# A change to a kernel

A Trainium2 kernel in raw Bass. Each change is traced through the code before it is run; then its result is given, and at the end why.

## The inputs

From the reference program:

~~~python
kernel_name = 'mk_lm_tower_d4_tok_ids512_r4_46eee4'
~~~

The reference program's inputs, by name, type and shape:

~~~text
x: int32 [2, 1024]
L0_tok_feature_table: float32 [121, 37]
L0_tok_special_embed: float32 [4, 128]
L0_tok_W1: float32 [37, 64]
L0_tok_b1: float32 [64]
L0_tok_W2: float32 [64, 128]
L0_tok_b2: float32 [128]
L0_attn_Wq: float32 [128, 128]
L0_attn_bq: float32 [128]
L0_attn_Wk: float32 [128, 128]
L0_attn_bk: float32 [128]
L0_attn_Wv: float32 [128, 128]
L0_attn_bv: float32 [128]
L0_ffn_fc1_w: float32 [512, 128]
L0_ffn_fc1_b: float32 [512]
L0_ffn_fc2_w: float32 [64, 512]
L0_ffn_fc2_b: float32 [64]
L1_attn_w_attn: float32 [128, 1544]
L1_attn_w_proj: float32 [512, 128]
L1_ffn_ln_g: float32 [128]
L1_ffn_ln_b: float32 [128]
L1_ffn_w_r: float32 [8, 128]
L1_ffn_b_r: float32 [8]
L1_ffn_W1: float32 [8, 128, 512]
L1_ffn_b1: float32 [8, 512]
L1_ffn_W2: float32 [8, 512, 128]
L1_ffn_b2: float32 [8, 128]
L2_attn_w_qkv: float32 [384, 128]
L2_attn_w_proj: float32 [128, 128]
L2_attn_b_proj: float32 [128]
L2_ffn_pos_w: float32 [128, 1, 3]
L2_ffn_pos_b: float32 [128]
L2_ffn_qkv_w: float32 [384, 128]
L2_ffn_qkv_b: float32 [384]
L2_ffn_wo_w: float32 [128, 128]
L2_ffn_wo_b: float32 [128]
L3_attn_Lambda_re: float32 [64]
L3_attn_Lambda_im: float32 [64]
L3_attn_B: float32 [64, 128, 2]
L3_attn_C: float32 [128, 64, 2]
L3_attn_D: float32 [128]
L3_attn_log_step: float32 [64]
L3_ffn_gate_w: float32 [128, 16]
L3_ffn_gate_b: float32 [16]
L3_ffn_shared_w1: float32 [128, 192]
L3_ffn_shared_b1: float32 [192]
L3_ffn_shared_w2: float32 [96, 128]
L3_ffn_shared_b2: float32 [128]
L3_ffn_shared_act: float32 [5]
L3_ffn_expert_w1: float32 [16, 128, 192]
L3_ffn_expert_b1: float32 [16, 192]
L3_ffn_expert_w2: float32 [16, 96, 128]
L3_ffn_expert_b2: float32 [16, 128]
L3_ffn_expert_act: float32 [16, 5]
~~~

## The kernel

This version passes the check below. Parts that the changes do not touch are left out, as marked.

~~~python
from contextlib import ExitStack
import numpy as np
import concourse.bass as bass
from concourse import mybir
F32 = mybir.dt.float32
I32 = mybir.dt.int32
ACT = mybir.ActivationFunctionType
ALU = mybir.AluOpType
AX = mybir.AxisListType
P = 128
D = 128
B = 2
S = 1024
N = B * S
TILES = N // P
CH = S // P
BF16 = mybir.dt.bfloat16
VOC = 121
EPS = 1e-5
BANK = 512
# ... lines 21 to 23 left out
    def sem(name):
        m.signals.append(nc.alloc_semaphore(prefix + name))
        return m.signals[-1]
# ... lines 27 to 69 left out
SCORE_UNITS = 10
SCORES = [("near", 0, 0), ("near", 1, 0), ("mid", 1, 0), ("near", 2, 0), ("far", 2, 0), ("far", 2, 1),
# ... lines 72 to 76 left out
def layernorm(nc, m, name, src, dst, dstT, gain=None, shift=None, loaded=None, fetch=None, pad=None):
    with ExitStack() as ctx:
        stats = ctx.enter_context(nc.sbuf_tensor(f"{name}_stats", [P, TILES, 6], F32))
        small = ctx.enter_context(nc.sbuf_tensor(f"{name}_small", [P, 8, TILES], F32))
        ps = ctx.enter_context(nc.psum_tensor(f"{name}_ps", [P, 4, BANK], F32))
        sem = signals(nc, m, f"{name}_")
        chain, var_ready, rstd_ready, normed, turned = (sem(x) for x in ("chain", "var_ready", "rstd_ready", "normed", "turned"))
        mean, rstd = small[:, 0, :], small[:, 1, :]
# ... lines 85 to 88 left out
        def _(dve):
            for k, of in enumerate(halves):
# ... lines 91 to 94 left out
                diff, sumsq, var = small[:, 2, of], small[:, 3, of], small[:, 4, of]
# ... lines 96 to 141 left out
def stage_l0_tables(nc, m, w):
    with ExitStack() as ctx:
        def sb(name, shape, dt=F32):
            return ctx.enter_context(nc.sbuf_tensor(f"l0_{name}", shape, dt))
        sem = signals(nc, m, "l0_")
# ... lines 147 to 159 left out
        stats, small = sb("stats", [VOC, 3, 6]), sb("small", [VOC, 5, 3])
        mean, rstd, diff, sumsq, var = (small[:, i, :] for i in range(5))
        ps_a, ps_e, ps_q, ps_k, ps_v, ps_s, ps_f, ps_t = (
# ... lines 163 to 179 left out
        cleared, filled, onehot_in, var_ready, rstd_ready, x_ready = (
            sem(x) for x in ("cleared", "filled", "onehot_in", "var_ready", "rstd_ready", "x_ready"))
# ... lines 182 to 218 left out
        def _(pe):
# ... lines 220 to 267 left out
            pe.matmul(ps_s[:, :], m.interp, m.fc1T[:, :, :].rearrange("p c d -> p (c d)"), start=True, stop=True).then_inc(w1f_ready, 1)
# ... lines 269 to 281 left out
        def _(act):
# ... lines 283 to 304 left out
            act.activation(m.wqkv0[:, :, :].rearrange("p c d -> p (c d)"), ps_t[:, 0:3 * P], ACT.Copy).then_inc(qkv_copied, 1)
# ... lines 306 to 319 left out
            act.activation(m.fc1T[:, :, :].rearrange("p c d -> p (c d)"), ps_t[:, :], ACT.Copy).then_inc(fc1T_in, 1)
# ... lines 321 to 333 left out
        def _(pool):
            pool.memset(special[:, :], 0.0).then_inc(cleared, 1)
            pool.memset(m.neghalf[:, :], -0.5).then_inc(filled, 1)
# ... lines 337 to 342 left out
            pool.wait_ge(var_ready, 1)
            pool.tensor_tensor(rstd[:, 0:1], var[:, 0:1], m.neghalf[0:VOC, 0:1], ALU.pow).then_inc(rstd_ready, 1)
# ... lines 345 to 353 left out
            pool.wait_ge(var_ready, 2)
            pool.tensor_tensor(rstd[:, 1:3], var[:, 1:3], m.neghalf[0:VOC, 0:2], ALU.pow).then_inc(rstd_ready, 1)
        @block.vector
        def _(dve):
# ... lines 358 to 368 left out
            dve.tensor_scalar(v_["turns"], v_["turns"], ROUND, None, ALU.subtract).then_inc(angle_step, 1)
# ... lines 370 to 377 left out
            def moments(of, step, first):
                dve.tensor_tensor(diff[:, of], stats[:, of, 1], stats[:, of, 4], ALU.subtract)
                dve.tensor_tensor(sumsq[:, of], stats[:, of, 2], stats[:, of, 5], ALU.add)
                dve.tensor_tensor(mean[:, of], stats[:, of, 1], stats[:, of, 4], ALU.add).then_inc(step, 1)
# ... lines 382 to 384 left out
                dve.scalar_tensor_tensor(diff[:, of], diff[:, of], 0.25, diff[:, of], ALU.mult, ALU.mult).then_inc(step, 1)
                dve.wait_ge(step, first + 2)
                dve.tensor_tensor(var[:, of], sumsq[:, of], diff[:, of], ALU.add).then_inc(var_ready, 1)
# ... lines 388 to 391 left out
            dve.bn_stats(stats[:, 0, :], emb[:, :]).then_inc(emb_step, 1)
            dve.wait_ge(emb_step, 2)
            moments(slice(0, 1), emb_step, 2)
            dve.wait_ge(rstd_ready, 1)
            dve.tensor_scalar(emb_n[:, :], emb[:, :], mean[:, 0:1], rstd[:, 0:1], ALU.subtract, ALU.mult).then_inc(emb_normed, 1)
# ... lines 397 to 410 left out
            dve.tensor_reduce(mx[:, :], ps_s[0:VOC, 0:B * VOC].rearrange("p (b v) -> p b v", b=B), AX.X, ALU.max).then_inc(max_step, 1)
# ... lines 412 to 434 left out
            dve.wait_ge(rstd_ready, 2)
# ... lines 436 to 438 left out
def stage_l0_ffn(nc, m, w):
    NP = N // 2
    with ExitStack() as ctx:
        def sb(name, shape, dt=F32):
            return ctx.enter_context(nc.sbuf_tensor(f"l0f_{name}", shape, dt))
        sem = signals(nc, m, "l0f_")
# ... lines 445 to 447 left out
        stats, small = sb("stats", [P, TILES, 6]), sb("small", [P, 5, TILES])
        mean, rstd, diff, sumsq, var = (small[:, i, :] for i in range(5))
        ps_s = ctx.enter_context(nc.psum_tensor("l0f_ps_s", [P, 2, BANK], F32))
        ps_h = ctx.enter_context(nc.psum_tensor("l0f_ps_h", [P, 2, BANK], F32))
        ps_c = ctx.enter_context(nc.psum_tensor("l0f_ps_c", [P, 2, BANK], F32))
        ps_o = ctx.enter_context(nc.psum_tensor("l0f_ps_o", [P, 2, BANK], F32))
        pairs_summed, pairs_copied = sem("pairs_summed"), sem("pairs_copied")
        hid_ready, hid_done, out_ready, out_done = (sem(x) for x in ("hid_ready", "hid_done", "out_ready", "out_done"))
        change_ready, change_done, looked = sem("change_ready"), sem("change_done"), sem("looked")
        ssm_step, bbar_ready, bbar_turned, bbar_in = (sem(x) for x in ("ssm_step", "bbar_ready", "bbar_turned", "bbar_in"))
        ln_step, var_ready, rstd_ready, normed, turned = (sem(x) for x in ("ln_step", "var_ready", "rstd_ready", "normed", "turned"))
# ... lines 459 to 465 left out
        def _(pe):
# ... lines 467 to 486 left out
            pe.transpose(ps_s[:, 0, ST:P], ssm.bbar[:, 1, :], m.ident[0:ST, 0:ST]).then_inc(bbar_turned, 1)
# ... lines 488 to 498 left out
            for t in range(TILES):
# ... lines 500 to 506 left out
                if t % 4 == 3:
                    ins.then_inc(out_ready, 1)
            pe.wait_ge(bbar_in, 1)
            for t in range(TILES):
                pe.wait_ge(normed, t + 1)
# ... lines 512 to 518 left out
        def _(act):
            for b in range(B):
                act.wait_ge(pairs_summed, b + 1)
                act.activation(sT[:, b * BANK:(b + 1) * BANK], ps_s[:, b, :], ACT.Copy).then_inc(pairs_copied, 1)
# ... lines 523 to 530 left out
            act.activation(ssm.w2[:, ST:P], ps_s[:, 0, 0:ST], ACT.Copy, scale=-1.0).then_inc(bbar_in, 1)
            act.activation(prime[:, :], m.pid, ACT.Exp, scale=-1.0)
            for g in range(GROUPS):
                act.wait_ge(turned, g + 1)
                act.activation(m.xnT[:, g * BANK:(g + 1) * BANK], turn_banks[g], ACT.Copy).then_inc(xnT_in, 1)
        @block.gpsimd
        def _(pool):
            for k, of in enumerate(halves):
                pool.wait_ge(var_ready, k + 1)
                pool.tensor_tensor(rstd[:, of], var[:, of], m.neghalf[:, of], ALU.pow).then_inc(rstd_ready, 1)
        @block.vector
        def _(dve):
# ... lines 543 to 566 left out
            dve.scalar_tensor_tensor(r.bbar[:, 0, :], r.B[:, :, 0], r.gr, r.tb[:, 0, :], ALU.mult, ALU.subtract).then_inc(bbar_ready, 1)
# ... lines 568 to 591 left out
            def moments(k):
# ... lines 593 to 596 left out
                dve.tensor_tensor(mean[:, of], stats[:, of, 1], stats[:, of, 4], ALU.add).then_inc(ln_step, 1)
# ... lines 598 to 600 left out
                dve.scalar_tensor_tensor(diff[:, of], diff[:, of], 0.25, diff[:, of], ALU.mult, ALU.mult).then_inc(ln_step, 1)
                dve.wait_ge(ln_step, 3 * k + 3)
                dve.tensor_tensor(var[:, of], sumsq[:, of], diff[:, of], ALU.add).then_inc(var_ready, 1)
            def normalise(k):
                dve.wait_ge(rstd_ready, k + 1)
                for t in range(k * CH, (k + 1) * CH):
                    dve.tensor_scalar(m.xn[:, t, :], m.h[:, t, :], mean[:, t:t + 1], rstd[:, t:t + 1],
                                      ALU.subtract, ALU.mult).then_inc(normed, 1)
            for g in range(GROUPS):
                dve.wait_ge(out_ready, g + 1)
                dve.tensor_copy(m.h[:, 4 * g:4 * g + 4, :], ps_o[:, g % 2, :].rearrange("p (t d) -> p t d", t=4)).then_inc(out_done, 1)
# ... lines 612 to 633 left out
SPLIT = 3 * 32
def router(nc, m, r, name, E, wrT, extra):
    G = E + extra
    with ExitStack() as ctx:
        def sb(x, shape, dt=F32):
            return ctx.enter_context(nc.sbuf_tensor(f"{name}_{x}", shape, dt))
        sem = signals(nc, m, f"{name}_")
        lg, left, pick, kept = (sb(x, [P, TILES, E]) for x in ("lg", "left", "pick", "kept"))
# ... lines 642 to 658 left out
        def _(dve):
# ... lines 660 to 684 left out
            link(dve.tensor_tensor(kept[:, :, :], kept[:, :, :], pick[:, :, :], ALU.add))
            dve.wait_ge(exps, 1)
            link(dve.tensor_tensor(r.gates[:, :, 0:E], r.gates[:, :, 0:E], kept[:, :, :], ALU.mult))
# ... lines 688 to 694 left out
        def sb(name, shape, dt=F32):
            return ctx.enter_context(nc.sbuf_tensor(f"l1f_{name}", shape, dt))
# ... lines 697 to 713 left out
TH, TW = 8, 16
def stage_l2_ffn(nc, m, w):
    with ExitStack() as ctx:
        def sb(name, shape, dt=F32):
            return ctx.enter_context(nc.sbuf_tensor(f"t_{name}", shape, dt))
        r = Core()
        r.xc = sb("xc", [P, N])
        r.v = sb("v", [P, TILES, TH, TW + 1])
# ... lines 722 to 725 left out
        sem = signals(nc, m, "t_")
# ... lines 727 to 733 left out
        def pad(pool):
            pool.memset(r.v[:, :, :, TW:TW + 1], 1.0)
# ... lines 736 to 739 left out
            for kind in range(2):
                pool.tensor_copy(r.wpad[:, kind, :, :].rearrange("p g (h x) -> p (g h) x", x=32)[:, :, 0:TW],
                                 m.wqkv3[:, kind, :].rearrange("p (gh d) -> p gh d", d=TW))
                pool.tensor_copy(r.brow[:, kind, :, :].rearrange("p g (h x) -> p (g h) x", x=32)[:, :, 0:TW],
                                 r.qkvb[:, kind * D:(kind + 1) * D].rearrange("p (gh d) -> p gh d", d=TW))
            pool.tensor_scalar(r.posw[:, 1:2], r.posw[:, 1:2], 1.0, None, ALU.add)
        layernorm(nc, m, "ln_l2f", m.h, m.xn, m.xnT, fetch=fetch, pad=pad)
        topk_attend(nc, m, r)
def topk_attend(nc, m, r):
    SC = float(D) ** -0.5
    PAIR, FIRST, AHEAD = 2 * TH, 8, 4
    KEPT = 4
    nc.disable_value_cache = True
    with ExitStack() as ctx:
        def sb(name, shape, dt=F32):
            return ctx.enter_context(nc.sbuf_tensor(f"ta_{name}", shape, dt))
        sem = signals(nc, m, "ta_")
        qT, kT = sb("qT", [P, 2, N]), sb("kT", [P, 2, N])
        vseq = sb("vseq", [P, CH, TH, 2 * TW])
        qz = sb("qz", [P, 2, TH, P])
        top, ntop = sb("top", [P, 2, 2, 8]), sb("ntop", [P, 4])
        left = sb("left", [P, 4, S])
        ex = sb("ex", [P, 4, S])
        exT = [t.rearrange("p (k j q) -> p k j q", j=CH, q=P)[:, k] for t in (sb("exT", [P, 4 * S])[:, :], m.xnT[:, :],
               m.xn[:, :, :].rearrange("p t d -> p (t d)")) for k in range(t.shape[1] // S)]
# ... lines 765 to 768 left out
        ps_s = ctx.enter_context(nc.psum_tensor("ta_ps_s", [P, 2, S], F32))
        ps_t = ctx.enter_context(nc.psum_tensor("ta_ps_t", [P, S], F32))
        ps_o = ctx.enter_context(nc.psum_tensor("ta_ps_o", [P, BANK], F32))
        ps_p = ctx.enter_context(nc.psum_tensor("ta_ps_p", [P, BANK], F32))
        proj_ready, proj_done, q_in, v_in = sem("proj_ready"), sem("proj_done"), sem("q_in"), sem("v_in")
        late_ready, late_done, late_v_ready, late_v_done = sem("late_ready"), sem("late_done"), sem("late_v_ready"), sem("late_v_done")
        max_done = [sem("first_max"), sem("second_max")]
        s_ready, s_free, first_out, left_ready, left_exp, kept, turned, exT_in = (
            sem(x) for x in ("s_ready", "s_free", "first_out", "left_ready", "left_exp", "kept", "turned", "exT_in"))
        acc_out, acc_turned, accT_in, shifted, rden_ready = (
            sem(x) for x in ("acc_out", "acc_turned", "accT_in", "shifted", "rden_ready"))
        values_done, o_ready, o_turned, oT_in, out_ready, out_in, out_used = (
# ... lines 781 to 786 stand in the diff
            at = Core()
            at.pair, at.item0, at.tile0 = pair, pair * PAIR, pair * 2
            at.key0 = [(pair + k) // (PAIRS // B) * S for k in range(2)]
            if not isinstance(pair, int):
                at.item0, at.tile0 = eng.snap(at.item0), eng.snap(at.tile0)
                if eng is nc.tensor:
                    at.key0 = [eng.snap(x) for x in at.key0]
            return at
        def steps(eng, step):
            for i in range(FIRST):
                step(place(eng, 0), i, False)
            with eng.Fori(0, PAIRS - 1) as pair:
                at = place(eng, pair)
                for i in range(FIRST, PAIR + FIRST):
                    step(at, i, False)
            for i in range(FIRST, PAIR + FIRST):
                step(place(eng, PAIRS - 1), i, True)
        def projected(seq, k):
            kind, grp, half = [(0, 0, 0), (1, 0, 0), (1, 0, 1), (0, 1, 0), (1, 1, 0), (1, 1, 1), (0, 0, 1), (0, 1, 1)][k]
            tokens = slice(seq * S + half * BANK, seq * S + (half + 1) * BANK)
            return kind, grp, tokens
        start_banks = [ps_t[:, 0:BANK], ps_t[:, BANK:2 * BANK], ps_o[:, :], ps_p[:, :]]
        @block.tensor
        def _(pe):
            def project(seq, k, bank):
                kind, grp, tokens = projected(seq, k)
                return pe.matmul(bank, r.wpad[:, kind, grp, :], r.xc[:, tokens], start=True, stop=True)
            def logits(at, i, begin=False):
# ... lines 815 to 820 left out
                pe.wait_ge(s_free, n + 1)
                for half in range(2):
                    ins = pe.matmul(ps_s[:, i % 2, half * BANK:(half + 1) * BANK], qz[:, odd, h, :],
                                    kT[:, grp, bass.ds(at.key0[i // PAIR] + half * BANK, BANK)], start=True, stop=True)
                ins.then_inc(s_ready, 1)
            def step(at, i, last):
                h, n = i % TH, at.item0 + i
                if i < FIRST:
                    if i >= 1:
                        pe.wait_ge(late_done, i)
                    project(1, i, ps_p[:, :]).then_inc(late_ready, 1)
                if i >= TH and h == 2:
                    tile = at.tile0 + (i // TH - 1)
                    pe.wait_ge(acc_out, tile + 2)
                    pe.wait_ge(out_used, tile + 1)
                    for grp in range(2):
                        ins = pe.transpose(ps_p[:, grp * P:(grp + 1) * P], acc[:, grp, :], m.ident)
                    ins.then_inc(acc_turned, 1)
                if i >= TH and h == 5:
                    tile = at.tile0 + (i // TH - 1)
                    pe.wait_ge(o_ready, tile + 1)
                    pe.transpose(ps_p[:, 0:P], o[:, :], m.ident).then_inc(o_turned, 1)
                if i >= TH and h == 6:
                    tile = at.tile0 + (i // TH - 1)
                    pe.wait_ge(oT_in, tile + 1)
                    pe.matmul(ps_p[:, 0:P], oT[:, :], m.wo[:, :], start=True, stop=False)
                    pe.matmul(ps_p[:, 0:P], m.one[0:1, :], r.wo_b[:, :], start=False, stop=True).then_inc(out_ready, 1)
# ... lines 848 to 854 stand in the diff
                if i < FIRST and i % 2 == 0:
                    if i >= 2:
                        pe.wait_ge(late_v_done, i // 2)
                    for k in range(2):
                        t, out = slice(S + (i + k) * P, S + (i + k + 1) * P), ps_o[:, (2 + k) * P:(3 + k) * P]
                        ins = pe.matmul(out, r.xc[:, t], m.wqkv3[:, 2, :], start=True, stop=True)
                    ins.then_inc(late_v_ready, 1)
                if i + AHEAD < PAIR or not last:
                    logits(at, i + AHEAD)
                if i < PAIR or not last:
                    if i % PAIR == 0:
                        pe.wait_ge(v_in, at.pair + (i // PAIR + 2))
                    if h % 4 == 3:
                        pe.wait_ge(exT_in, n + 1)
                        if h == 3:
# ... lines 870 to 876 stand in the diff
                        ins.then_inc(values_done, 1)
                if i == FIRST - 1:
                    pe.wait_ge(late_done, FIRST)
            def project_first(k):
                project(0, k, start_banks[k % 4]).then_inc(proj_ready, 1)
            for n in range(4):
                pe.matmul(ps_p[:, n:n + 1], r.brow[0:1, n // 2, n % 2, :], m.one[0:1, 0:1], start=True, stop=True)
            pe.matmul(ps_p[0:1, P:2 * P], r.bv[:, :], m.wo[:, :], start=True, stop=True).then_inc(b_ready, 1)
            spin(pe, m, ps_s[:, 0, 0:BANK], 4)
# ... lines 886 to 897 left out
            for t in range(CH):
                ins = pe.matmul(ps_t[:, t * P:(t + 1) * P], r.xc[:, t * P:(t + 1) * P], m.wqkv3[:, 2, :], start=True, stop=True)
            ins.then_inc(v_ready, 1)
            for i in range(2, AHEAD):
                logits(place(pe, 0), i, True)
            pe.wait_ge(q_in, 1)
            pe.wait_ge(v_done, 1)
# ... lines 905 to 910 stand in the diff
                act.activation(vseq[:, :, :, 0:TW + 1], r.v[:, bass.ds(tile, CH), :, :], ACT.Copy).then_inc(v_in, 1)
            def copy_projection(seq, k, bank):
                kind, grp, tokens = projected(seq, k)
                return act.activation((qT, kT)[kind][:, grp, tokens], bank, ACT.Identity, bias=r.bpad[:, kind, grp:grp + 1])
            def all_exp(at, i):
# ... lines 916 to 918 left out
                act.activation(ex[:, i % 4, :], ps_s[:, i % 2, :], ACT.Exp, bias=ntop[:, i % 4:i % 4 + 1], scale=SC).then_inc(s_free, 1)
# ... lines 920 to 922 left out
            def turn(at, i):
                act.wait_ge(turned, at.item0 + (i + 1))
                act.activation(exT[i % 8].rearrange("p j q -> p (j q)"), ps_t[:, :], ACT.Copy).then_inc(exT_in, 1)
            def step(at, i, last):
                h, n = i % TH, at.item0 + i
                if i + 1 < PAIR or not last:
                    all_exp(at, i + 1)
                if i < PAIR or not last:
                    act.wait_ge(left_ready, n + 1)
                    act.activation(left[:, i % 4, :], left[:, i % 4, :], ACT.Exp, bias=ntop[:, i % 4:i % 4 + 1], scale=SC).then_inc(left_exp, 1)
                if i >= TH and h == 1:
                    act.wait_ge(values_done, at.tile0 + i // TH)
                    act.activation(acc[:, :, :].rearrange("p g q -> p (g q)"), ps_o[:, 0:2 * P], ACT.Copy).then_inc(acc_out, 1)
                if i >= TH and h == 2:
                    act.wait_ge(acc_turned, at.tile0 + i // TH)
                    act.activation(accT[:, :], ps_p[:, 0:2 * P], ACT.Copy).then_inc(accT_in, 1)
# ... lines 939 to 945 stand in the diff
                    turn(at, i - 1)
                if i + 2 < PAIR or not last:
                    shift(at, i + 2)
                if i < FIRST:
                    act.wait_ge(late_ready, i + 1)
                    copy_projection(1, i, ps_p[:, :]).then_inc(late_done, 1)
                if i < FIRST and i % 2 == 1:
                    act.wait_ge(late_v_ready, i // 2 + 1)
                    act.activation(r.v[:, CH + i - 1:CH + i + 1, :, 0:TW],
                                   ps_o[:, 2 * P:4 * P].rearrange("p (t h d) -> p t h d", t=2, h=TH), ACT.Copy).then_inc(late_v_done, 1)
                if i == FIRST - 1:
                    act.wait_ge(late_v_done, FIRST // 2)
                if i == PAIR and not last:
                    act.wait_ge(values_done, at.tile0 + 2)
                    act.nop(nofuse=True)
                    fetch_values((at.pair + 1) // (PAIRS // B) * CH)
            act.activation(prime[:, :], m.pid, ACT.Exp, scale=-1.0)
            act.sem_inc(s_free, 2)
# ... lines 964 to 974 left out
            keep_projection(6)
            keep_projection(7)
            act.wait_ge(v_ready, 1)
            act.activation(r.v[:, 0:CH, :, 0:TW], ps_t[:, :].rearrange("p (t h d) -> p t h d", t=CH, h=TH), ACT.Copy).then_inc(v_done, 1)
            act.wait_ge(v_done, 1)
# ... lines 980 to 987 stand in the diff
                                             qT[:, grp, bass.ds(at.pair * (2 * P) + tile_rel * P, P)].unsqueeze(1).broadcast_to([P, 4, P]),
# ... lines 989 to 995 stand in the diff
                if i >= TH and h == 3:
                    tile = at.tile0 + (i // TH - 1)
                    by_head = accT[:, :].rearrange("p (h d) -> p h d", h=TH)
# ... lines 999 to 1005 stand in the diff
                    pool.tensor_tensor(hh, hh, out[:, :].unsqueeze(1), ALU.add).then_inc(out_used, 1)
                if i % TH == 2 and (i < TH or not last):
                    query(at, i // TH + 1)
                if i == FIRST - 1:
                    pool.wait_ge(late_done, FIRST)
            pool.memset(vseq[:, :, :, :], 0.0).then_inc(v_in, 1)
            pool.sem_inc(kept, KEPT)
            pool.sem_inc(out_used, 1)
            for grp in range(2):
                pool.wait_ge(proj_done, (1, 4)[grp])
                pool.tensor_tensor(qz[:, 0, 4 * grp:4 * grp + 4, :], qT[:, grp, 0:P].unsqueeze(1).broadcast_to([P, 4, P]),
# ... lines 1017 to 1022 stand in the diff
                dve.wait_ge(s_ready, at.item0 + (i + 1))
                dve.nop(nofuse=True)
                dve.max(top[:, i % 2, 0, :], ps_s[:, i % 2, :]).then_inc(max_done[0], 1)
            def first_replace(at, i):
                dve.wait_ge(max_done[0], at.item0 + (i + 1))
                dve.wait_ge(kept, at.item0 + (i + 1))
                dve.nop(nofuse=True)
                dve.match_replace(left[:, i % 4, :], top[:, i % 2, 0, :], ps_s[:, i % 2, :], -BIG).then_inc(first_out, 1)
            def second_max(at, i):
                dve.wait_ge(first_out, at.item0 + (i + 1))
                dve.nop(nofuse=True)
                dve.max(top[:, i % 2, 1, :], left[:, i % 4, :]).then_inc(max_done[1], 1)
            def second_replace(at, i):
# ... lines 1036 to 1041 stand in the diff
                    first_max(at, i + 1)
                if here:
                    second_max(at, i)
                if more:
# ... lines 1046 to 1051 stand in the diff
                    dve.reciprocal(rden[:, :], accT[:, :].rearrange("p (h d) -> p h d", h=TH)[:, :, TW]).then_inc(rden_ready, 1)
            for b in range(B):
                x, z = b * S, (b + 1) * S
                dve.tensor_scalar(r.xc[:, x:z], m.xnT[:, x:z], r.posw[:, 1:2], r.posb[:, 0:1], ALU.mult, ALU.add).then_inc(conv_step, 1)
                dve.wait_ge(conv_step, 3 * b + 1)
                dve.scalar_tensor_tensor(r.xc[:, x + 1:z], m.xnT[:, x:z - 1], r.posw[:, 0:1], r.xc[:, x + 1:z], ALU.mult, ALU.add)\
                   .then_inc(conv_step, 1)
                dve.wait_ge(conv_step, 3 * b + 2)
                dve.scalar_tensor_tensor(r.xc[:, x:z - 1], m.xnT[:, x + 1:z], r.posw[:, 2:3], r.xc[:, x:z - 1], ALU.mult, ALU.add)\
                   .then_inc(conv_step, 1)
                if b == 0:
                    dve.wait_ge(b_ready, 1)
                    dve.tensor_copy(r.bpad[:, :, :].rearrange("p a b -> p (a b)"), ps_p[:, 0:4]).then_inc(b_in, 1)
                    dve.tensor_tensor(r.wo_b[:, :], r.wo_b[:, :], ps_p[0:1, P:2 * P], ALU.add).then_inc(b_in, 1)
# ... lines 1066 to 1071 stand in the diff
        return ctx.enter_context(nc.sbuf_tensor(f"l3_{name}", shape, dt))
    r = Core()
    r.w1, r.w2, r.v1, r.v2, r.dd = (sb(x, [P, P]) for x in ("w1", "w2", "v1", "v2", "dd"))
# ... lines 1075 to 1081 stand in the diff
    with ExitStack() as ctx:
        def sb(name, shape, dt=F32):
            return ctx.enter_context(nc.sbuf_tensor(f"l3r_{name}", shape, dt))
        sem = signals(nc, m, "l3r_")
        z1, z2, z = sb("z1", [P, 2, BANK]), sb("z2", [P, 2, BANK]), sb("z", [P, 2, BANK])
        y, u, v = sb("y", [P, JOBS, BANK]), sb("u", [P, 2, BANK]), sb("v", [P, 2, BANK])
        ps_1 = ctx.enter_context(nc.psum_tensor("l3r_ps_1", [P, 2, BANK], F32))
        ps_2 = ctx.enter_context(nc.psum_tensor("l3r_ps_2", [P, 2, BANK], F32))
        ps_o = ctx.enter_context(nc.psum_tensor("l3r_ps_o", [P, 2, BANK], F32))
        bu_ready, bu_used, z_ready, y_ready, u_ready, v_ready, out_ready, out_used = (
            sem(k) for k in ("bu_ready", "bu_used", "z_ready", "y_ready", "u_ready", "v_ready", "out_ready", "out_used"))
        block = ctx.enter_context(nc.Block())
        @block.tensor
        def _(pe):
            def drive(j):
                if j >= 2:
                    pe.wait_ge(bu_used, j - 1)
                pe.matmul(ps_1[:, j % 2, :], r.w1[:, :], m.xnT[:, j * BANK:(j + 1) * BANK], start=True, stop=True)
                pe.matmul(ps_2[:, j % 2, :], r.w2[:, :], m.xnT[:, j * BANK:(j + 1) * BANK], start=True, stop=True).then_inc(bu_ready, 1)
            drive(0)
            for j in range(JOBS):
# ... lines 1103 to 1106 left out
                if j >= 2:
                    pe.wait_ge(out_used, j - 1)
                for t in range(4):
                    c = slice(t * P, (t + 1) * P)
                    pe.matmul(ps_o[:, j % 2, c], u[:, j % 2, c], r.v1[:, :], start=True, stop=False)
                    pe.matmul(ps_o[:, j % 2, c], v[:, j % 2, c], r.v2[:, :], start=False, stop=False)
                    ins = pe.matmul(ps_o[:, j % 2, c], m.xnT[:, j * BANK + t * P:j * BANK + (t + 1) * P], r.dd[:, :], start=False, stop=True)
                ins.then_inc(out_ready, 1)
        @block.vector
        def _(dve):
            def add(j):
                dve.wait_ge(out_ready, j + 1)
                hh = m.h[:, 4 * j:4 * j + 4, :]
                dve.tensor_tensor(hh, hh, ps_o[:, j % 2, :].rearrange("p (t d) -> p t d", t=4), ALU.add).then_inc(out_used, 1)
            for j in range(JOBS):
                k, c = j % 2, slice((j % 2) * BANK, (j % 2 + 1) * BANK)
# ... lines 1123 to 1132 left out
                if j >= 2:
                    dve.wait_ge(out_ready, j - 1)
# ... lines 1135 to 1139 left out
        def _(pool):
            for j in range(JOBS):
                k, c = j % 2, slice((j % 2) * BANK, (j % 2 + 1) * BANK)
                pool.wait_ge(y_ready, j + 1)
                if j >= 2:
                    pool.wait_ge(out_ready, j - 1)
                pool.tensor_tensor(v[:, k, :], y[:, j, :], r.sin[:, c], ALU.mult).then_inc(v_ready, 1)
L3_E, L3_I = 16, 96
def stage_l3_ffn(nc, m, w):
    G = L3_E + 1
    with ExitStack() as ctx:
        def sb(name, shape, dt=F32):
            return ctx.enter_context(nc.sbuf_tensor(f"l3f_{name}", shape, dt))
        r = Core()
        r.hT, r.gates = m.xnT, sb("gates", [P, TILES, G])
# ... lines 1155 to 1161 left out
        sem = signals(nc, m, "l3f_")
# ... lines 1163 to 1184 left out
def l3_expert_scalars(nc, m, r):
    G = L3_E + 1
    with ExitStack() as ctx:
        size, ex, clamp = (ctx.enter_context(nc.sbuf_tensor(f"l3s_{x}", [G, 2], F32)) for x in ("size", "ex", "clamp"))
        one = ctx.enter_context(nc.sbuf_tensor("l3s_one", [G, 6], F32))
        sem = signals(nc, m, "l3s_")
# ... lines 1191 to 1193 left out
        def _(act):
            act.wait_ge(dve_step, 1)
            act.activation(ex[:, :], size[:, :], ACT.Exp, scale=-1.0).then_inc(act_step, 1)
            act.wait_ge(dve_step, 2)
            act.activation(ex[:, :], ex[:, :], ACT.Ln).then_inc(act_step, 1)
# ... lines 1199 to 1219 left out
def l3_experts(nc, m, r, w):
    E, G, NB = L3_E, L3_E + 1, L3_BLOCKS
    SHARED, PAIRS = TILES // 2, TILES // 2 + B * NB // 2
# ... lines 1223 to 1225 left out
    with ExitStack() as ctx:
        def sb(name, shape, dt=F32):
            return ctx.enter_context(nc.sbuf_tensor(f"l3e_{name}", shape, dt))
        sem = signals(nc, m, "l3e_")
# ... lines 1230 to 1294 left out
        def _(pool):
            def scatter(b, t, k):
                pool.indirect_dma_start(r.rows_dram[b], bass.IndirectOffsetOnAxis(r.slot[:, k, b * CH + t:b * CH + t + 1], axis=0),
                                        m.xn[:, b * CH + t, :], None).then_inc(scattered[b], 16)
# ... lines 1299 to 1509 left out
def slots(nc, m, r, name, E, blocks, scale=None, warm=0):
    with ExitStack() as ctx:
        def sb(x, shape, dt=F32):
            return ctx.enter_context(nc.sbuf_tensor(f"{name}_{x}", shape, dt))
        sem = signals(nc, m, f"{name}_")
        kept, where = sb("kept", [P, TILES, E]), sb("where", [P, 2, TILES, E])
# ... lines 1516 to 1521 left out
        ps_t = ctx.enter_context(nc.psum_tensor(f"{name}_ps_t", [P, BANK], F32))
# ... lines 1523 to 1527 left out
        def _(pe):
            pe.wait_ge(dve_step, 1)
            pe.matmul(ps_t[:, 0:TILES * E], m.one, kept[:, :, :].rearrange("p t e -> p (t e)"), start=True, stop=True).then_inc(ranked, 1)
            pe.matmul(ps_r[:, 0:TILES * E], m.before, kept[:, :, :].rearrange("p t e -> p (t e)"), start=True, stop=True).then_inc(ranked, 1)
# ... lines 1532 to 1579 left out
def l1_ffn_early(nc, m, w):
    r = m.l1f
    r.rows_dram = [nc.dram_tensor(f"l1f_rows{b}", (L1_BLOCKS * P, D), F32).ap() for b in range(B)]
    sem = signals(nc, m, "l1f_")
    r.s_router, r.n_router = sem("router"), 48
    r.s_cleared, r.s_small = sem("cleared"), sem("small")
# ... lines 1586 to 1596 left out
    def sb(name, shape, dt=F32):
        return ctx.enter_context(nc.sbuf_tensor(f"l1f_{name}", shape, dt))
# ... lines 1599 to 1614 left out
def l1_norm(nc, m, r):
    with ExitStack() as ctx:
        stats = ctx.enter_context(nc.sbuf_tensor("ln_l1f_stats", [P, TILES, 6], F32))
        small = ctx.enter_context(nc.sbuf_tensor("ln_l1f_small", [P, 4, TILES], F32))
        wide = ctx.enter_context(nc.sbuf_tensor("ln_l1f_wide", [P, 2, 2, CH], F32))
        rates = ctx.enter_context(nc.sbuf_tensor("ln_l1f_rates", [P, 2, 2, CH], F32))
        ps = ctx.enter_context(nc.psum_tensor("ln_l1f_ps", [P, 4, BANK], F32))
        sem = signals(nc, m, "ln_l1f_")
        chain, var_ready, rate_ready, normed, turned, scaled = (
            sem(x) for x in ("chain", "var_ready", "rate_ready", "normed", "turned", "scaled"))
        mean, diff, sumsq, var = (small[:, i, :] for i in range(4))
# ... lines 1626 to 1628 left out
        def _(dve):
            for k, of in enumerate(halves):
# ... lines 1631 to 1636 left out
                dve.tensor_tensor(mean[:, of], stats[:, of, 1], stats[:, of, 4], ALU.add).then_inc(chain, 1)
# ... lines 1638 to 1640 left out
                dve.scalar_tensor_tensor(diff[:, of], diff[:, of], 0.25, diff[:, of], ALU.mult, ALU.mult).then_inc(chain, 1)
                dve.wait_ge(chain, 4 * k + 3)
                dve.tensor_tensor(var[:, of], sumsq[:, of], diff[:, of], ALU.add).then_inc(chain, 1)
                dve.wait_ge(chain, 4 * k + 4)
                dve.tensor_scalar(wide[:, k, 0, :], var[:, of], 1.0 + EPS, EPS * EPS, ALU.mult, ALU.add)
                dve.tensor_scalar(wide[:, k, 1, :], var[:, of], EPS, None, ALU.add).then_inc(var_ready, 1)
            for t in range(TILES):
                if t % CH == 0:
                    dve.wait_ge(rate_ready, t // CH + 1)
                dve.tensor_scalar(r.hn[:, t, :], m.h[:, t, :], mean[:, t:t + 1], rates[:, t // CH, 0, t % CH:t % CH + 1],
                                  ALU.subtract, ALU.mult).then_inc(normed, 1)
# ... lines 1652 to 1655 left out
        def _(pool):
            half_power = m.neghalf[:, :].rearrange("p (a t) -> p a t", a=2)
            for k in range(2):
                pool.wait_ge(var_ready, k + 1)
                pool.tensor_tensor(rates[:, k, :, :], wide[:, k, :, :], half_power, ALU.pow).then_inc(rate_ready, 1)
# ... lines 1661 to 1665 left out
        def _(pe):
            spin(pe, m, ps[:, 3, :], 8)
            for t in range(TILES):
                pe.wait_ge(normed, t + 1)
# ... lines 1670 to 1680 left out
def l1_experts_l2_attn(nc, m, r, w):
    E, NB = 8, L1_BLOCKS
# ... lines 1683 to 1686 left out
    with ExitStack() as ctx:
        def sb(name, shape, dt=F32):
            return ctx.enter_context(nc.sbuf_tensor(f"l1e_{name}", shape, dt))
        sem = signals(nc, m, "l1e_")
# ... lines 1691 to 1718 left out
        stats, small = sb("stats", [P, TILES, 6]), sb("small", [P, 4, TILES])
        rstd, diff, sumsq, var = (small[:, i, :] for i in range(4))
# ... lines 1721 to 1725 left out
        ps = ctx.enter_context(nc.psum_tensor("l1e_ps", [P, 8, BANK], F32))
        ps_x, ps_u, ps_d, ps_b = (ps[:, 2 * i:2 * i + 2, :] for i in range(4))
        ps_q, ps_y, ps_t = ps[:, 0:4, :], ps[:, 4:6, :], ps[:, 6, :]
# ... lines 1729 to 1739 left out
        ln_step, var_ready, rstd_ready, h_turned, hT_in = (sem(x) for x in ("ln_step", "var_ready", "rstd_ready", "h_turned", "hT_in"))
# ... lines 1741 to 1743 left out
        av_ready, qk_pool, summed, oT_in, spread, y_in, regrouped, yT_in, out_ready, out_used = (
# ... lines 1745 to 2153 left out
def spin(pe, m, bank, n):
    for _ in range(n):
        pe.matmul(bank[:, 0:256], m.ident, m.consts[:, 0:256], start=True, stop=True)
def l1_retention(nc, m, early):
    FAR, MID, NEAR = 0, 1, 2
    RING = 3
    with ExitStack() as ctx:
        def sb(name, shape, dt=F32):
            return ctx.enter_context(nc.sbuf_tensor(f"l1h_{name}", shape, dt))
        sem = signals(nc, m, "l1h_")
# ... lines 2164 to 2170 left out
        spread = m.xn[:, 2:14, :].rearrange("p t d -> p (t d)").rearrange("p (t z) -> p t z", z=SPLIT)
# ... lines 2172 to 2182 left out
        work = ctx.enter_context(nc.psum_tensor("l1h_work", [P, 4, BANK], F32))
# ... lines 2184 to 2189 left out
        den_step, normed, out_filled, added = (sem(x) for x in ("den_step", "normed", "out_filled", "added"))
# ... lines 2191 to 2261 left out
        def _(pe):
# ... lines 2263 to 2280 left out
            def log(n, k):
# ... lines 2282 to 2285 left out
                else:
                    bank = aux_bank()
# ... lines 2288 to 2290 left out
            def col_(n, b):
                pe.wait_ge(LT_in, (1, 3)[b])
                bank = work[:, 2, :] if b == 0 else aux_bank()
# ... lines 2294 to 2303 left out
            def gap(n, k):
                b, quad, c, pair = n // 2, n % 2, k // 2, k % 2
                split_ready(pe, 2 * b + c // 2)
                bank = aux_bank()
# ... lines 2308 to 2311 left out
            def out(n, c):
                pe.wait_ge(normed, 4 * n + c + 1)
                bank = aux_bank()
# ... lines 2315 to 2345 left out
            def values(n, u):
# ... lines 2347 to 2355 left out
                last = u == SCORE_UNITS - 1 or SCORES[u + 1][1] != c
# ... lines 2357 to 2605 left out
    def sb(name, shape, dt=F32):
        return ctx.enter_context(nc.sbuf_tensor(name, shape, dt))
# ... lines 2608 to 2612 left out
    m.ident, m.interp, m.pairmean, m.one = (part[x] for x in ("ident", "interp", "pairmean", "one"))
    m.ropecos, m.ropesin, m.expand, m.pid = (part[x] for x in ("ropecos", "ropesin", "expand", "pid"))
    m.quarter, m.order, m.before, m.firsts = part["quarter"], part["order"], part["before"], part["firsts"]
    m.plain = part["plain"]
    m.h, m.xn, m.xnT = sb("h", [P, TILES, D]), sb("xn", [P, TILES, D]), sb("xnT", [P, N])
    m.gate_x, m.gate_w = m.xn[:, 0, :], m.xn[:, 1, :]
    m.neghalf = sb("neghalf", [P, TILES])
# ... lines 2620 to 2628 left out
    def sb(name, shape, dt=F32):
        return ctx.enter_context(nc.sbuf_tensor(name, shape, dt))
# ... lines 2631 to 2640 left out
    r.B, r.C, r.D = sb("l3p_B", [SSM_ST, D, 2]), sb("l3p_C", [P, SSM_ST, 2]), sb("l3p_D", [P, 1])
    r.par, r.small = sb("l3p_par", [P, 3]), sb("l3p_small", [P, 32])
# ... lines 2643 to 2684 left out
~~~

## The check

Each version is built for the chip and then run in the instruction-level simulator with its race detector on. The run must end, and the outputs must be finite and agree with the reference within bounds. A version can fail by a data race, a semaphore race, a deadlock, NaN or inf, wrong values, a read of memory that it has not written, or a refusal by the build. The simulator fills memory that was never written with NaN and refuses most reads of bytes that still belong to an earlier tile.

## Change 1, to the kernel above

~~~diff
--- before.py
+++ after.py
@@ -781,6 +781,11 @@
             sem(x) for x in ("values_done", "o_ready", "o_turned", "oT_in", "out_ready", "out_in", "out_used"))
         b_ready, b_in, conv_step, q_first, v_ready, v_done = (
             sem(x) for x in ("b_ready", "b_in", "conv_step", "q_first", "v_ready", "v_done"))
+        stats, small = sb("stats", [P, TILES, 6]), sb("small", [P, 5, TILES])
+        mean, rstd = small[:, 0, :], small[:, 1, :]
+        norm_step, var_ready, rstd_ready, normed, norm_turned, last_kept, last_added = (
+            sem(x) for x in ("norm_step", "var_ready", "rstd_ready", "normed", "norm_turned", "last_kept", "last_added"))
+        groups = [slice(0, 8), slice(8, TILES - 1), slice(TILES - 1, TILES)]
         block = ctx.enter_context(nc.Block())
         PAIRS = TILES // 2
         def place(eng, pair):
@@ -848,7 +853,14 @@
                 if i < PAIR or not last:
                     if i >= 1:
                         pe.wait_ge(exT_in, at.item0 + i)
-                    pe.wait_ge(kept, n + (KEPT + 1))
+                    if last and i == PAIR - 1:
+                        for j in range(CH):
+                            for q in range(3):
+                                pe.matmul(ps_o[32 * q:32 * q + 2 * TW, P:2 * P], vseq[:, j, 4 + q, :],
+                                          exT[(i - 3 + q) % 8][:, j, :], start=(j == 0), stop=(j == CH - 1))
+                        pe.wait_ge(last_kept, 1)
+                    else:
+                        pe.wait_ge(kept, n + (KEPT + 1))
                     for j in range(CH):
                         ins = pe.transpose(ps_t[:, j * P:(j + 1) * P], ex[:, i % 4, j * P:(j + 1) * P], m.ident)
                     ins.then_inc(turned, 1)
@@ -870,7 +882,7 @@
                             pe.wait_ge(acc_out, at.tile0 + (i // TH + 1))
                         grp = h // 4
                         for j in range(CH):
-                            for q in range(4):
+                            for q in range(3 if last and i == PAIR - 1 else 0, 4):
                                 ins = pe.matmul(ps_o[32 * q:32 * q + 2 * TW, grp * P:(grp + 1) * P], vseq[:, j, 4 * grp + q, :],
                                                 exT[(i - 3 + q) % 8][:, j, :], start=(j == 0), stop=(j == CH - 1))
                     if h == TH - 1:
@@ -905,6 +917,16 @@
             pe.wait_ge(proj_done, 8)
             pe.wait_ge(conv_step, 6)
             steps(pe, step)
+            pe.wait_ge(s_free, PAIRS * PAIR + 2)
+            pe.wait_ge(exT_in, PAIRS * PAIR)
+            for t in range(TILES):
+                if t == TILES - 1:
+                    spin(pe, m, ps_t[:, 0:BANK], 3)
+                pe.wait_ge(normed, t + 1)
+                bank = ps_t[:, BANK:BANK + P] if t == TILES - 1 else ps_s[:, t // 8, (t % 8) * P:(t % 8 + 1) * P]
+                ins = pe.transpose(bank, m.xn[:, t, :], m.ident)
+                if t % 4 == 3 or t == TILES - 2:
+                    ins.then_inc(norm_turned, 1)
         @block.scalar
         def _(act):
             def fetch_values(tile):
@@ -939,7 +961,7 @@
                 if i >= TH and h == 5:
                     act.wait_ge(o_turned, at.tile0 + i // TH)
                     act.activation(oT[:, :], ps_p[:, 0:P], ACT.Copy).then_inc(oT_in, 1)
-                if i >= TH and h == 6:
+                if i >= TH and h == 6 and not (last and i > PAIR):
                     act.wait_ge(out_ready, at.tile0 + i // TH)
                     act.activation(out[:, :], ps_p[:, 0:P], ACT.Copy).then_inc(out_in, 1)
                 if 1 <= i <= PAIR or (i > PAIR and not last):
@@ -980,8 +1002,16 @@
             act.wait_ge(v_in, 1)
             fetch_values(0)
             steps(act, step)
+            for k, (a, b) in enumerate(((0, 4), (4, 8), (8, 12), (12, TILES - 1), (TILES - 1, TILES))):
+                act.wait_ge(norm_turned, k + 1)
+                bank = ps_t[:, BANK:BANK + P] if k == 4 else ps_s[:, a // 8, a % 8 * P:(a % 8 + b - a) * P]
+                act.activation(m.xnT[:, a * P:b * P], bank, ACT.Copy)
         @block.gpsimd
         def _(pool):
+            def normalizer(k):
+                of = groups[k]
+                pool.wait_ge(var_ready, k + 1)
+                pool.tensor_tensor(rstd[:, of], small[:, 4, of], m.neghalf[:, of], ALU.pow).then_inc(rstd_ready, 1)
             def query(at, tile_rel):
                 for grp in range(2):
                     ins = pool.tensor_tensor(qz[:, tile_rel % 2, 4 * grp:4 * grp + 4, :],
@@ -989,7 +1019,7 @@
                                              m.quarter.unsqueeze(2).broadcast_to([P, 4, P]), ALU.mult)
                 ins.then_inc(q_in, 1)
             def step(at, i, last):
-                if i < PAIR or not last:
+                if i < PAIR - 1 or not last:
                     pool.wait_ge(left_exp, at.item0 + (i + 1))
                     pool.tensor_tensor(ex[:, i % 4, :], ex[:, i % 4, :], left[:, i % 4, :], ALU.subtract).then_inc(kept, 1)
                 h = i % TH
@@ -999,7 +1029,9 @@
                     pool.wait_ge(rden_ready, tile + 1)
                     pool.tensor_tensor(o[:, :].rearrange("p (h d) -> p h d", h=TH), by_head[:, :, 0:TW],
                                        rden[:, :].unsqueeze(2).broadcast_to([P, TH, TW]), ALU.mult).then_inc(o_ready, 1)
-                if i >= TH and h == 7:
+                if last and i in (PAIR, PAIR + 1):
+                    normalizer(i - PAIR)
+                if i >= TH and h == 7 and not (last and i > PAIR):
                     tile = at.tile0 + (i // TH - 1)
                     pool.wait_ge(out_in, tile + 1)
                     hh = m.h[:, bass.ds(tile, 1), :]
@@ -1017,6 +1049,7 @@
                                    m.quarter.unsqueeze(2).broadcast_to([P, 4, P]), ALU.mult).then_inc((q_first, q_in)[grp], 1)
             pool.wait_ge(proj_done, 8)
             steps(pool, step)
+            normalizer(2)
         @block.vector
         def _(dve):
             def first_max(at, i):
@@ -1036,6 +1069,54 @@
                 dve.wait_ge(max_done[1], at.item0 + (i + 1))
                 dve.nop(nofuse=True)
                 dve.match_replace(left[:, i % 4, :], top[:, i % 2, 1, :], left[:, i % 4, :], -BIG).then_inc(left_ready, 1)
+            def spread(k):
+                of = groups[k]
+                diff, sumsq, var = small[:, 2, of], small[:, 3, of], small[:, 4, of]
+                dve.wait_ge(norm_step, 3 * k + 1)
+                dve.tensor_tensor(diff, stats[:, of, 1], stats[:, of, 4], ALU.subtract)
+                dve.tensor_tensor(sumsq, stats[:, of, 2], stats[:, of, 5], ALU.add)
+                dve.tensor_tensor(mean[:, of], stats[:, of, 1], stats[:, of, 4], ALU.add).then_inc(norm_step, 1)
+                dve.wait_ge(norm_step, 3 * k + 2)
+                dve.tensor_scalar(mean[:, of], mean[:, of], 0.5, None, ALU.mult)
+                dve.tensor_scalar(sumsq, sumsq, 1.0 / D, EPS, ALU.mult, ALU.add)
+                dve.scalar_tensor_tensor(diff, diff, 0.25, diff, ALU.mult, ALU.mult).then_inc(norm_step, 1)
+                dve.wait_ge(norm_step, 3 * k + 3)
+                dve.tensor_tensor(var, sumsq, diff, ALU.add).then_inc(var_ready, 1)
+            def measure(a, b):
+                for t in range(a, b):
+                    ins = dve.bn_stats(stats[:, t, :], m.h[:, t, :])
+                return ins
+            def normalize(a, b):
+                for t in range(a, b):
+                    dve.tensor_scalar(m.xn[:, t, :], m.h[:, t, :], mean[:, t:t + 1], rstd[:, t:t + 1],
+                                      ALU.subtract, ALU.mult).then_inc(normed, 1)
+            def first_norms():
+                dve.wait_ge(out_used, TILES - 1)
+                measure(0, 5)
+                k = (PAIR - 1) % 4
+                dve.wait_ge(left_exp, PAIRS * PAIR)
+                dve.tensor_tensor(ex[:, k, :], ex[:, k, :], left[:, k, :], ALU.subtract).then_inc(last_kept, 1)
+                measure(5, 8).then_inc(norm_step, 1)
+                spread(0)
+                measure(8, TILES - 2)
+                dve.wait_ge(out_used, TILES)
+                measure(TILES - 2, TILES - 1).then_inc(norm_step, 1)
+                spread(1)
+                dve.wait_ge(values_done, TILES)
+                dve.wait_ge(rstd_ready, 1)
+                normalize(0, 5)
+            def last_norms():
+                t = TILES - 1
+                normalize(5, 8)
+                dve.wait_ge(rstd_ready, 2)
+                normalize(8, t)
+                dve.wait_ge(out_ready, TILES)
+                dve.tensor_tensor(m.h[:, t, :], m.h[:, t, :], ps_p[:, 0:P], ALU.add).then_inc(last_added, 1)
+                dve.wait_ge(last_added, 1)
+                measure(t, TILES).then_inc(norm_step, 1)
+                spread(2)
+                dve.wait_ge(rstd_ready, 3)
+                normalize(t, TILES)
             def step(at, i, last):
                 more, here = i + 1 < PAIR or not last, i < PAIR or not last
                 if more:
@@ -1046,6 +1127,8 @@
                     first_replace(at, i + 1)
                 if here:
                     second_replace(at, i)
+                if last and i == PAIR:
+                    first_norms()
                 if i >= TH and i % TH == 3:
                     tile = at.tile0 + (i // TH - 1)
                     dve.wait_ge(accT_in, tile + 1)
@@ -1066,6 +1149,7 @@
             first_max(place(dve, 0), 0)
             first_replace(place(dve, 0), 0)
             steps(dve, step)
+            last_norms()
 SSM_ST = 64
 def ssm_memory(nc, m, ctx):
     def sb(name, shape, dt=F32):
@@ -1075,7 +1159,6 @@
     r.cos, r.sin, r.fade = sb("cos", [P, S]), sb("sin", [P, S]), sb("fade", [P, 1])
     m.ssm = r
 def stage_l3_attn(nc, m, w):
-    layernorm(nc, m, "ln_l3a", m.h, m.xn, m.xnT)
     ssm_run(nc, m, m.ssm)
 def ssm_run(nc, m, r):
     JOBS = N // BANK
~~~

### Trace

1. Hunks in diff order.
   - Declarations: `stats` (384 B per partition), `small` (320 B), seven semaphores, and `groups` 0:8, 8:15, 15:16.
   - PE i=15 of the last pair: three of the four value matmuls are issued early, and `last_kept` replaces `kept`.
   - PE value loop: only q=3 remains there.
   - PE tail: 16 transposes into `ps_s` and `ps_t`, plus a spin, counted on `norm_turned`.
   - ACT: the last `out` copy is dropped, and five copies to `m.xnT` are added.
   - Pool: `normalizer` is added; item 127's subtract and tile 15's add are dropped.
   - DVE: `first_norms` and `last_norms` are added.
   - `stage_l3_attn`: its `layernorm` call is removed.

2. Counts. The last pass has pair 7, item0=112, tile0=14, i=8..23. `kept` begins at 4 through `pool.sem_inc(kept, KEPT)`. Pool now stops at i=14 (item 126), so the total is 131.
   - PE at i=14 has n=126 and waits for 131, which is met.
   - PE at i=15 would have needed 132, but takes the `last_kept` branch.
   - DVE `first_replace` asks for at most 112+16=128.
   No printed wait asks for 132.

3. `out_used` begins at 1 and rises once per tile. `not (last and i > PAIR)` keeps i=15 (tile 14) and drops i=23 (tile 15), so the total is 16. PE at i=18 handles tile 15 and waits for 16, which is met. `out_in` ends at 15, and Pool's last wait is tile 14+1=15. Both drops match.

4. Early matmuls. PE first waits `exT_in` for 112+15=127, so items up to 126 have been turned. The reads are exT[(15-3+q)%8] = slots 4, 5, 6, which hold items 124, 125, 126. Could their `start` erase a live sum in `ps_o`? On trn2, by the Trainium skill's PSUM page, a start clears the bits of one bank in the quadrants written. Group 0 (columns 0:P) closed at i=11, and quadrants 0, 1, 2 each open at j=0. Later q=3 opens only quadrant 3, so the three finished sums keep their data. ACT's previous read of `ps_o` is held off by the `acc_out` wait printed ahead of the value loop, for 14+2=16 (its guard is among the left-out lines). The early matmuls come four steps after the h=3 trip; the intervening line 869 is not visible, but ACT's tile 14 copy is also proven by PE's own `acc_out` wait for 16 at i=10. That closes it from printed text alone.

5. The subtract moved to DVE. k=(16-1)%4=3. `dve.wait_ge(left_exp, PAIRS * PAIR)` is 128, the last ACT exponential. ACT is strict FIFO, and `ex[:, 3, :]` came from its earlier `all_exp(15)`. PE then waits `last_kept` before transposing slot 3. Both operands are SBUF tensors starting at partition 0, so the instruction is legal.

6. Could this cycle? DVE at i=16 waits in this order:
   - `out_used` 15: tile 13's add, made in the loop's last trip.
   - `left_exp` 128: ACT at i=15, fed by DVE's `second_replace(15)`.
   - `out_used` 16: Pool at i=15, needing `out_in` 15 from ACT at i=14, needing PE at i=14. All precede PE's `last_kept` wait.
   - `values_done` 16: PE at i=15 needs `exT_in` 128 from ACT `turn(15)` at i=16, which needs `turned` 128, which needs `last_kept`, already given.
   - `rstd_ready` 1: Pool at i=16, after `var_ready` 1.
   No edge turns back.

7. The remaining chain for tile 15. ACT at i=17 copies acc; PE at i=18 turns it; ACT at i=18 gives accT; DVE at i=19 gives `rden`. Pool reaches i=19 after `normalizer(1)` at i=17, whose `var_ready` 2 comes from `spread(1)` inside `first_norms`, ahead of DVE's i=19. Then `o_ready` 16, PE at i=21, ACT at i=21, and PE at i=22 raises `out_ready` to 16. DVE's `last_norms` waits for exactly that. PE meets its tail waits only afterwards, so there is no deadlock.

8. DVE read-after-write, which the Vector page says program order alone does not make safe. `norm_step` runs as follows.
   - k=0: `measure(5,8)` gives 1, mean gives 2, diff gives 3; the waits are 1, 2, 3.
   - k=1: `measure(14,15)` gives 4, then 5 and 6; the waits are 4, 5, 6.
   - k=2: 7, 8, 9.
   Unsignalled earlier operations in each batch finish before the signalled last one, as DVE is FIFO. Tile 15's add increments `last_added`, which is waited before `measure(15,16)`. `normalize` reads `mean` behind the 3k+3 wait and `rstd` behind `rstd_ready` 1, 2 or 3.

9. Who reads `m.h` when? `measure(0,14)` needs tiles 0..13: count 15 = 1+14. Tile 14 is read after 16. Tile 15 is added by DVE alone from `ps_p[:, 0:P]`, its only PSUM input. PE writes nothing into `ps_p` after i=22, and ACT's last `ps_p` read precedes `oT_in`.

10. Does `m.xn` still serve as storage when it is overwritten? `exT` slots 6 and 7 are `m.xn`, and slots 4 and 5 are `m.xnT`. The first `normalize` follows `dve.wait_ge(values_done, TILES)`, so the last value matmul is complete, with all four q included. ACT's `m.xnT` writes follow `norm_turned`, itself behind `normed`.

11. PE tail. `s_free` totals 128+2=130, which is the number waited for. DVE's last `ps_s` read is `first_replace(15)`; `second_max(15)` waits `first_out`, and `normed` follows it. `exT_in` 128 frees `ps_t` before the spin. Banks: t=0..3 use `ps_s` bank 0, 4..7 bank 1, 8..11 bank 2, 12..14 bank 3; the spin uses `ps_t` bank 0, and t=15 `ps_t` bank 1. `norm_turned` rises at t=3, 7, 11, 14, 15, five times, against k+1=1..5. ACT always reads a bank PE has left. Widths: k=3 reads 512:896 of `ps_s[:,1]`, 384 columns, into `m.xnT` 1536:1920; k=4 has 128 columns.

12. Arithmetic. mean = half the sum of the two half means; variance = (M2+M2)/D + EPS + 0.25·diff². Pool raises it to -0.5 with `m.neghalf[:, of]`, 8, 7 and 1 columns wide. This agrees with the printed moments elsewhere, and Pool touches no PSUM.

13. The five ACT copies carry no increment, and `drive(0)` in the next block reads `m.xnT` without a wait. Does anything order them? In the printed `pad`, Pool copies `r.wpad` with no increment, inside `layernorm`, and PE reads it in `topk_attend`'s own `nc.Block()` with no wait on it. Block ends therefore order completed writes in this program. The removed `layernorm` took no `loaded` or `fetch`, so no weight wait goes with it. Stage order itself is among the left-out lines.

14. Space grows by 704 B in a stage whose full sum cannot be formed. PSUM stays at 4+2+1+1 = 8 banks.

15. Weighing: no fault was found. The riskiest access is `normalize(0, 5)` writing `m.xn` over `exT` slot 6; `dve.wait_ge(values_done, TILES)` closes it. Residual doubt lies in the unsignalled `m.xnT` copies at the block's end and the left-out lines. The forecast is that the version will pass.

Verdict before the run: it passes the check (chance of passing: 86 in 100).

### Result

The version passed the check. It also gave the right result on a Trainium2 chip.

## Why change 1 passed

A near version failed with a data race:

~~~text
PsumBankConflict: PSUM bank conflict (core 0): PE WRITE(ta_ps_s) and the earlier Activation READ(ta_ps_s) both use PSUM bank 3, partitions 0-31, and nothing orders them: the earlier instruction is Activation instruction #991 and engine PE is only synchronized with Activation instructions through #987.
Prior Instruction I-11499 : ACT Activation wait:S[ta_norm_turned]>=4 out=[dt.float32@xnT_set+1536:[[2048, 128], [1, 384]]] in=[dt.float32@ta_ps_s_set+1536:[[2048, 128], [1, 384]], 0, 1, 0] func=ActivationFunctionType.Copy 
[cut]
~~~

From that version to this one:

~~~diff
--- before.py
+++ after.py
@@ -924,5 +924,6 @@
                     spin(pe, m, ps_t[:, 0:BANK], 3)
                 pe.wait_ge(normed, t + 1)
-                ins = pe.transpose(ps_s[:, t // 8, (t % 8) * P:(t % 8 + 1) * P], m.xn[:, t, :], m.ident)
+                bank = ps_t[:, BANK:BANK + P] if t == TILES - 1 else ps_s[:, t // 8, (t % 8) * P:(t % 8 + 1) * P]
+                ins = pe.transpose(bank, m.xn[:, t, :], m.ident)
                 if t % 4 == 3 or t == TILES - 2:
                     ins.then_inc(norm_turned, 1)
@@ -1004,5 +1005,6 @@
             for k, (a, b) in enumerate(((0, 4), (4, 8), (8, 12), (12, TILES - 1), (TILES - 1, TILES))):
                 act.wait_ge(norm_turned, k + 1)
-                act.activation(m.xnT[:, a * P:b * P], ps_s[:, a // 8, a % 8 * P:(a % 8 + b - a) * P], ACT.Copy)
+                bank = ps_t[:, BANK:BANK + P] if k == 4 else ps_s[:, a // 8, a % 8 * P:(a % 8 + b - a) * P]
+                act.activation(m.xnT[:, a * P:b * P], bank, ACT.Copy)
         @block.gpsimd
         def _(pool):
~~~

The easiest place to break is PE's last transpose. ACT's k=3 copy reads `ps_s[:, 1, 512:896]`, in bank 3, once `norm_turned` reaches 4. PE raises that at t=14 and goes on; its remaining wait, `pe.wait_ge(normed, t + 1)`, is met by DVE, and nothing printed makes it follow that copy.

In the near version t=15 wrote `ps_s[:, 1, 896:1024]`: other columns, same bank. The message names ACT instruction #991, waiting `S[ta_norm_turned]>=4` and reading 384 columns from offset 1536, which is that copy. It says PE is synchronized only through #987. The PE instruction is not named; likely it is the t=15 transpose.

The rule is the message's, and the PSUM skill page agrees: two engines on one bank and quadrant must be ordered, and disjoint columns do not help.

Here `bank = ps_t[:, BANK:BANK + P] if t == TILES - 1` moves that write to the second bank of `ps_t`, and ACT's k=4 copy reads the same place. That bank's earlier reader, `turn`, is closed by `pe.wait_ge(exT_in, PAIRS * PAIR)`, 128. The spin uses the other `ps_t` bank. The near version on a chip: not run.

The trace in hindsight. Step 11 decided it: it put t=12..14 in bank 3 of `ps_s` and t=15 in `ps_t`, so "ACT always reads a bank PE has left".

Step 4 is false in "its guard is among the left-out lines" and "the intervening line 869 is not visible". The guard is printed: `if h == 3:`, directly above the lines that stand in the diff. Its conclusion stands, since i=11 has h=3 and waits for 14+2=16.

Step 13 rested on inference about the block's end, with parts of `layernorm` and of PE's program left out. The pass supports that ordering of the `m.xnT` copies in the simulator, and the chip gave the right result. Step 14 left the space total open; the build accepted it.

To carry over. When a tail overlaps PE transposes with ACT copies out of PSUM, place each write and read by bank and quadrant, not by columns. A PE write into a bank and quadrant already handed to ACT needs a wait, or a Block's end, that follows ACT's read, or another bank or quadrant.
